# A change to a kernel

A Trainium2 kernel in raw Bass for eight cores. Each change is traced through the code before it is run; then its result is given, and at the end why.

## The inputs

From the reference program:

~~~python
kernel_name = 'mk_sandwich_d1_jaxref_1024_717a54'
~~~

The reference program's inputs, by name, type and shape, before any split over the cores:

~~~text
L0_attn_x: float32 [8, 4096, 1024]
L0_attn_norm1_w: float32 [1024]
L0_attn_norm1_b: float32 [1024]
L0_attn_gate_w: float32 [1024, 2048]
L0_attn_gate_b: float32 [2048]
L0_attn_state_w: float32 [1024, 1024]
L0_attn_state_b: float32 [1024]
L0_attn_out_w: float32 [1024, 1024]
L0_attn_out_b: float32 [1024]
L0_attn_norm2_w: float32 [1024]
L0_attn_norm2_b: float32 [1024]
L0_attn_mlp_w1: float32 [1024, 4096]
L0_attn_mlp_b1: float32 [4096]
L0_attn_mlp_w2: float32 [4096, 1024]
L0_attn_mlp_b2: float32 [1024]
L0_ffn_router_w: float32 [1024, 8]
L0_ffn_router_b: float32 [8]
L0_ffn_sw1: float32 [1024, 2048]
L0_ffn_sb1: float32 [2048]
L0_ffn_sw2: float32 [2048, 1024]
L0_ffn_sb2: float32 [1024]
L0_ffn_rw1: float32 [8, 1024, 2048]
L0_ffn_rb1: float32 [8, 2048]
L0_ffn_rw2: float32 [8, 2048, 1024]
L0_ffn_rb2: float32 [8, 1024]
~~~

## The kernel

This version passes the check below. Parts that the changes do not touch are left out, as marked.

~~~python
import numpy as np
from contextlib import ExitStack
import concourse.bass as bass
import concourse.mybir as mybir
from concourse.bass_utils import run_bass_kernel_spmd
F32 = mybir.dt.float32
BF16 = mybir.dt.bfloat16
I32 = mybir.dt.int32
AF = mybir.ActivationFunctionType
ALU = mybir.AluOpType
AX = mybir.AxisListType
D = 1024
DC = 8
TT = 512
TC = 4
HM = 4096
HF = 2048
# ... lines 18 to 41 stand in the diff
    dx = nc.dram_tensor("x", [S, D], F32, kind="ExternalInput")
    dy = nc.dram_tensor("y", [S, D], F32, kind="ExternalOutput")
# ... lines 44 to 57 left out
    d_id = nc.dram_tensor("ident_f32", [128, 128], F32, kind="ExternalInput")
    d_bconst = nc.dram_tensor("bconst", [128, 512], BF16, kind="ExternalInput")
    d_slot0 = nc.dram_tensor("slot0", [NSL, 2], I32, kind="ExternalInput")
# ... lines 61 to 67 stand in the diff
    ec1 = [nc.dram_tensor(f"ec1{h}", [NE * 128, 8192], BF16, kind="Internal") for h in "ab"]
    ec2 = [nc.dram_tensor(f"ec2{h}", [NE * 128, 8192], BF16, kind="Internal") for h in "ab"]
    sc1 = nc.dram_tensor("sc1", [128, 8 * HF], BF16, kind="Internal")
    sc2 = nc.dram_tensor("sc2", [128, 16 * D], BF16, kind="Internal")
    yd = nc.dram_tensor("yd", [NT, 128, 4096], BF16, kind="Internal")
    x1d = nc.dram_tensor("x1d", [S, D], F32, kind="Internal")
# ... lines 74 to 78 left out
    sb = lambda n, s, d=F32: ctx.enter_context(nc.sbuf_tensor(n, s, d))
    ident = sb("ident", [128, 128])
    bconst = sb("bconst_s", [128, 512], BF16)
    identb, tri, ones128 = bconst[:, 0:128], bconst[:, 128:256], bconst[:, 256:384]
    ones_b = bconst[0:1, 256:384]
    iotas = sb("iotas_s", [128, 64])
    IO_E, IO_E4, IO_P, IO_J = 0, 8, 16, 20
    rowsb = sb("rowsb", [1, 2048 + 16], BF16)
    rb2all = sb("rb2all", [NE + 1, 1024], BF16)
    w2kT = sb("w2kT", [NE + 1, S], BF16)
    routw = sb("routw", [128, 64], BF16)
    colsb = sb("colsb", [128, 128])
    CB_STATE, CB_GATE, CB_MLP1, CB_SB1 = 0, 8, 24, 56
# ... lines 92 to 95 left out
    hcol = sb("hcol", [128, 16])
    stx = sb("stx", [128, 48])
# ... lines 98 to 103 stand in the diff
    r01 = sb("r01", [128, 8])
    rr = sb("rr", [128, 4])
# ... lines 106 to 113 left out
    tmp = sb("tmp", [128, 32])
    w2k = sb("w2k", [128, 32])
    mb = sb("mb", [128, 32], BF16)
    runb = sb("runb", [128, 8])
# ... lines 118 to 134 left out
    at = lambda n, off, s, d=F32: nc.alloc_sbuf_tensor_at(n, s, d, offset=A0 + off * K)
    GW = at("GW", 0, [128, 16384], BF16)
    STW = at("STW", 32, [128, 8192], BF16)
    X0 = [at("X0a", 48, [128, 4096]), at("X0b", 64, [128, 4096])]
    Ftn = at("Ftn", 80, [128, 4096])
# ... lines 140 to 144 left out
    DR = [at(f"DR{i}", 144 + 2 * i, [128, 512]) for i in range(2)]
    Bys = [at(f"Bys{i}", 152 + 8 * i, [128, 4096], BF16) for i in range(2)]
# ... lines 147 to 160 stand in the diff
           [at("EW1ba", 48, [128, 8192], BF16), at("EW1bb", 64, [128, 8192], BF16)]]
    EW2 = [[at("EW2aa", 32, [128, 8192], BF16), at("EW2ab", 112, [128, 8192], BF16)],
# ... lines 163 to 165 left out
    RB = [at(f"RB{i}", 148 + i, [128, 16]) for i in range(2)]
    HE = [at(f"HE{i}", 152 + 8 * i, [128, 16 * GT], BF16) for i in range(2)]
# ... lines 168 to 170 left out
    HS = [at("HS0", 32, [128, 8192], BF16), at("HS1", 112, [128, 8192], BF16)]
    AC = [at(f"AC{i}", 80 + 4 * i, [128, D]) for i in range(4)]
# ... lines 173 to 186 stand in the diff
        c_pt0 c_pt1 c_pt2 c_xg0 c_xg1 c_w10a c_w10b c_w11a c_w11b c_w20a c_w20b c_w21a c_w21b
        c_f1a c_f1b c_f2a c_f2b
# ... lines 189 to 191 left out
    sm = {n: ctx.enter_context(nc.semaphore(n)) for n in names}
# ... lines 193 to 197 left out
    rows_t = lambda d, t: d.ap()[t * TT:(t + 1) * TT, :].rearrange("(tc p) f -> p tc f", p=128)
    fold = lambda buf: buf[:, :].rearrange("p (tc f) -> p tc f", f=D)
    chunk = lambda d, c: d.ap()[c * 128:(c + 1) * 128, :]
    on = lambda ap: bass.IndirectOffsetOnAxis(ap=ap, axis=0)
# ... lines 202 to 213 stand in the diff
    convs = [(ec[h].ap()[e * 128:(e + 1) * 128, :].rearrange("p (c n) -> p c n", n=1024),
              kcn(dw["rw1"].ap()[e], 0, h * 1024, 1024) if ec is ec1 else kcn(dw["rw2"].ap()[e], h * 1024, 0, 1024))
             for e in range(NE) for ec in (ec1, ec2) for h in range(2)]
# ... lines 217 to 221 left out
    def sync_program(q):
        q.dma_start(ident[:, :], d_id.ap()).then_inc(sm["c_id"], 16)
        q.dma_start(fold(X0[0]), rows_t(dx, 0)).then_inc(c_x[0], 16)
# ... lines 225 to 231 left out
        q.dma_start(Bys[0][:, 0:2 * D].bitcast(F32), dw["state_b"].ap()).then_inc(sm["c_sb"], 16)
        q.dma_start(sld.ap(), d_slot0.ap()).then_inc(sm["c_sl0"], 16)
        for t in range(NT):
            if t + 2 < NT:
                q.wait_ge(sm["v_tn"], t + 1)
                q.dma_start(fold(X0[t % 2]), rows_t(dx, t + 2)).then_inc(c_x[t % 2], 16)
            else:
                q.wait_ge(sm["v_tn"], t + 1)
                q.dma_start(fold(M[t % 2]), rows_t(dx, t % 2)).then_inc(sm[f"c_m{t % 2}"], 16)
            if t >= 1:
                q.wait_ge(sm["v_scan"], 8 * t)
# ... lines 243 to 303 stand in the diff
                q.wait_ge(sm["p_sh"], 16 * (t - 1))
            q.dma_start(XL[t % 2][:, :], xtd.ap()[t]).then_inc(sm[f"c_xl{t % 2}"], 16)
# ... lines 306 to 343 left out
    def gpsimd_program(g):
        def cast(i):
            dst, source = convs[i]
            g.dma_start(dst, source).then_inc(sm[f"c_cv{i // 4}"], 16)
# ... lines 348 to 365 left out
        for t in range(NT - 1):
            g.wait_ge(sm["p_state"], 16 * t + 1)
            if t < 2:
                for i in range(9 * t, 9 * t + 9):
                    src, k0, n0 = man[i]
                    g.dma_start(wcache.ap()[i].rearrange("p (c n) -> p c n", n=512),
                                kcn(dw[src].ap(), k0, n0, 512)).then_inc(sm["c_rc"], 16)
# ... lines 373 to 377 left out
        def scatter_ids(t):
            g.wait_ge(sm["v_idx"], t + 1)
            for n in range(TC * t, TC * t + TC):
                for i in range(2):
# ... lines 382 to 395 stand in the diff
        bound = g.to_reg(NE * 128 - 1)
        g.wait_ge(sm["c_sca"], 16 * 8 * NT)
# ... lines 398 to 417 left out
        def load_first(j, h):
# ... lines 419 to 425 stand in the diff
        def load_second(j, h):
            if j < 2:
                g.wait_ge(sm["v_tn4"], NT)
                g.wait_ge(sm["c_x1"], 16 * NT)
# ... lines 430 to 475 left out
    def tensor_program(pe):
        def piece(kind, t, i):
            g = RIDX[(kind, t, i)]
            pe.wait_ge(sm[f"c_r{g % NR}"], 16 * (g // NR + 1))
            return RS[g % NR]
# ... lines 481 to 515 left out
        def state(t, fo):
# ... lines 517 to 521 left out
            for which in range(2):
# ... lines 523 to 528 left out
                for kc in range(DC):
                    c0 = kc * 1024 + fo * 128
                    ins = pe.matmul(BK(4 + (2 * fo + which) % 4), STW[:, c0:c0 + 128],
# ... lines 532 to 605 stand in the diff
            pe.wait_ge(sm["v_fin"], 4 * (t + 1))
            for tc in range(TC):
                for kc in range(DC):
                    pe.matmul(BK(3)[:, tc * 8:tc * 8 + 8], xT[:, kc * 512 + tc * 128: kc * 512 + (tc + 1) * 128],
                              routw[:, kc * 8:(kc + 1) * 8], start=(kc == 0), stop=False)
                ins = pe.matmul(BK(3)[:, tc * 8:tc * 8 + 8], ones_b, rowsb[0:1, 2048:2048 + 8],
# ... lines 612 to 632 stand in the diff
        for fc in range(DC):
            tr1(0, fc)
        for t in range(NT):
# ... lines 636 to 642 left out
            for fo in range(8):
# ... lines 644 to 646 left out
                    tr1(t + 1, 5 + 2 * fo)
# ... lines 648 to 675 stand in the diff
        weights_t(NT - 1)
        tensor_experts(pe)
        tensor_shared(pe)
    def tensor_experts(pe):
        def transposed(j):
# ... lines 681 to 684 left out
            for q in range(2):
                if j >= 1:
                    pe.wait_ge(sm["a_he"], 16 * (j - 1) + 13 + q)
                for kk in range(4):
                    for h in range(2):
                        ins = pe.transpose(BKB(q)[:, kk * GT + h * 128:kk * GT + (h + 1) * 128],
# ... lines 691 to 734 left out
    def tensor_shared(pe):
# ... lines 736 to 749 left out
        for t in range(NT):
# ... lines 751 to 753 left out
            for tc in range(TC):
                for fh in range(2):
                    n = 8 * t + 2 * tc + fh
                    bk = 4 + n % 4
# ... lines 758 to 762 left out
                    pe.matmul(BK(bk), w2kT[:, t * TT + tc * 128:t * TT + (tc + 1) * 128],
                              rb2all[:, fh * 512:(fh + 1) * 512], start=False, stop=True).then_inc(sm["p_sw2"], 1)
    def scalar_program(s):
        def xnf(t, fc):
            s.wait_ge(sm["p_tr1"], 8 * t + fc + 1)
            s.activation(XNF[:, fc * 512:(fc + 1) * 512], BK(fc % 4), AF.Identity,
                         scale=colsb[:, CB_N1W + fc:CB_N1W + fc + 1],
                         bias=colsb[:, CB_N1B + fc:CB_N1B + fc + 1]).then_inc(sm["a_xnf"], 1)
# ... lines 771 to 785 stand in the diff
            xnf(0, fc)
        for t in range(NT):
            for fo in range(8):
                s.wait_ge(sm["p_gate"], 16 * t + fo + 1)
                s.activation(BK(fo % 4), BK(fo % 4), AF.Silu,
                             bias=colsb[:, CB_GATE + fo:CB_GATE + fo + 1]).then_inc(sm["a_silu"], 1)
            for fo in range(8):
                s.wait_ge(sm["p_gate"], 16 * t + 8 + fo + 1)
                s.activation(Bgg[:, fo * 512:(fo + 1) * 512], BK(fo % 4), AF.Silu,
                             bias=colsb[:, CB_GATE + 8 + fo:CB_GATE + 8 + fo + 1]).then_inc(sm["a_gg"], 1)
# ... lines 796 to 798 left out
            else:
                s.wait_ge(sm["v_scan"], 8 * t)
            s.activation(dtmp[:, :], BK(7), AF.Exp, bias=bbar[:, 0:1])
            s.drain()
            s.activation(drep[:, :], dtmp[:, :], AF.Ln, bias=1.0).then_inc(sm["a_ds"], 1)
            s.drain()
            s.activation(darep[:, :], drep[:, :], AF.Exp, scale=-1.0).then_inc(sm["a_da"], 1)
            if t + 1 < NT:
                s.wait_ge(sm["v_xg"], 8 * (t + 1))
# ... lines 808 to 828 stand in the diff
            if j >= 2:
                s.wait_ge(sm["p_e2"], 4 * (j - 1))
            for hc in range(16):
                s.wait_ge(sm["p_e1"], 16 * j + hc + 1)
                s.activation(HE[par][:, hc * GT:(hc + 1) * GT], BK(hc % 4)[:, 0:GT], AF.Gelu,
                             bias=RB[par][:, hc:hc + 1]).then_inc(sm["a_he"], 1)
        for t in range(NT):
            for hc in range(16):
                s.wait_ge(sm["p_sh"], 16 * t + hc + 1)
# ... lines 838 to 843 left out
    def vector_program(v):
        def newton(dst, var, n):
            v.tensor_scalar(nv[:, 0:n], var, EPS, None, ALU.add)
            v.drain()
            v.tensor_scalar(ni[:, 0:n], nv[:, 0:n].bitcast(I32), 1, None, ALU.logical_shift_right)
            v.drain()
            v.tensor_scalar(dst.bitcast(I32), ni[:, 0:n], -1.0, 1597463007.0, ALU.mult, ALU.add)
            v.drain()
            for _ in range(3):
                v.scalar_tensor_tensor(nt_[:, 0:n], dst, -0.5, dst, ALU.mult, ALU.mult)
                v.drain()
                v.tensor_tensor(nt_[:, 0:n], nt_[:, 0:n], nv[:, 0:n], ALU.mult)
                v.drain()
                v.scalar_tensor_tensor(dst, nt_[:, 0:n], 1.5, dst, ALU.add, ALU.mult)
                v.drain()
        def stats(src, st, mv):
            for tc in range(TC):
                for h in range(2):
                    v.bn_stats(st[:, tc * 12 + 6 * h: tc * 12 + 6 * h + 6],
                               src[:, tc * 1024 + 512 * h: tc * 1024 + 512 * (h + 1)])
            v.drain()
            aggregate(st, mv)
        def aggregate(st, mv):
            for tc in range(TC):
                v.bn_aggr(mv[:, tc * 2:tc * 2 + 2], st[:, tc * 12:tc * 12 + 12])
            v.drain()
        def normed(dst, src, mean, scale):
            for tc in range(TC):
                ins = v.tensor_scalar(dst[:, tc * 1024:(tc + 1) * 1024], src[:, tc * 1024:(tc + 1) * 1024],
                                      mean[tc], scale[tc], ALU.subtract, ALU.mult)
            return ins
        cols4 = lambda buf, c0, step=1: [buf[:, c0 + step * tc:c0 + step * tc + 1] for tc in range(TC)]
# ... lines 876 to 900 left out
        def normed0(t):
            if t >= 1:
                v.wait_ge(sm["p_tr1"], 8 * t)
            normed(Ftn, X0[t % 2], cols4(mean0, TC * t), cols4(r01, 4 * (t % 2))).then_inc(sm["v_tn"], 1)
        def to_bf16(t, fc):
# ... lines 906 to 966 stand in the diff
        v.memset(rb2all[:, :], 0.0)
# ... lines 968 to 972 left out
        for fc in range(DC):
            to_bf16(0, fc)
        for t in range(NT):
# ... lines 976 to 997 left out
            if t + 2 < NT:
# ... lines 999 to 1004 stand in the diff
                    if t >= 2:
# ... lines 1006 to 1011 stand in the diff
                                       ALU.add, ALU.mult).then_inc(sm["v_u"], 1)
                v.wait_ge(sm["p_state"], 16 * t + 2 * fo + 2)
                v.drain()
                v.scalar_tensor_tensor(DR[fo % 2][:, :], BK(4 + (2 * fo + 1) % 4), bias, UR[fo % 2][:, :],
                                       ALU.add, ALU.mult).then_inc(sm["v_dbu"], 1)
# ... lines 1017 to 1022 left out
                v.tensor_tensor_scan(Bys[par][:, fo * 512:(fo + 1) * 512], darep[:, :], DR[fo % 2][:, :], init,
                                     ALU.mult, ALU.add).then_inc(sm["v_scan"], 1)
            v.drain()
# ... lines 1026 to 1048 stand in the diff
        vector_tables(v)
        vector_experts(v)
        vector_shared(v, newton)
    def vector_routing(v):
        g3 = lambda buf: buf[:, 0:32].rearrange("p (c e) -> p c e", e=NE)
        per_c = lambda buf, c0: buf[:, c0:c0 + TC].unsqueeze(2).to_broadcast([128, TC, NE])
        per_e = lambda buf, c0: buf[:, c0:c0 + NE].unsqueeze(1).to_broadcast([128, TC, NE])
# ... lines 1056 to 1066 left out
        def logits_max(t):
            lg = BK(3)[:, 0:32].rearrange("p (c e) -> p c e", e=NE)
            v.wait_ge(sm["p_rt"], t + 1)
            v.reduce_max(smr[:, 0:4], lg, axis=AX.X)
            v.drain()
            v.tensor_tensor(g3(px), lg, per_c(smr, 0), ALU.subtract).then_inc(sm["v_sub"], 1)
        def routed(t):
            w1c = wts[:, TC * t:TC * t + TC]
            w2c = wts[:, NCH + TC * t:NCH + TC * t + TC]
            v.wait_ge(sm["a_exp"], t + 1)
            v.reduce_sum(smr[:, 4:8], g3(px), axis=AX.X)
            v.drain()
            v.reciprocal(smr[:, 8:12], smr[:, 4:8])
            v.drain()
            v.tensor_tensor(g3(px), g3(px), per_c(smr, 8), ALU.mult)
            v.drain()
            first_of_max(px, w1c, tmp, oh1)
            v.scalar_tensor_tensor(px[:, :], oh1[:, :], -2.0, px[:, :], ALU.mult, ALU.add)
            v.drain()
            first_of_max(px, w2c, tmp, oh2)
            v.tensor_tensor(mb[:, :], oh1[:, :], oh2[:, :], ALU.add).then_inc(sm["v_mb"], 1)
            if t >= 1:
                v.wait_ge(sm["p_wt"], t)
            v.tensor_tensor(g3(w2k), g3(oh1), w1c.unsqueeze(2).to_broadcast([128, TC, NE]), ALU.mult)
            v.tensor_tensor(g3(tmp), g3(oh2), w2c.unsqueeze(2).to_broadcast([128, TC, NE]), ALU.mult)
# ... lines 1092 to 1102 stand in the diff
            v.reduce_sum(smr[:, 16:20], g3(oh1), axis=AX.X)
            v.reduce_sum(smr[:, 20:24], g3(oh2), axis=AX.X)
            v.drain()
            v.tensor_copy(ridx[:, TC * t:TC * t + TC], smr[:, 16:20])
            v.tensor_copy(ridx[:, NCH + TC * t:NCH + TC * t + TC], smr[:, 20:24]).then_inc(sm["v_idx"], 1)
# ... lines 1108 to 1252 left out
def kernel(**inputs):
    S = inputs["L0_attn_x"].shape[1]
# ... lines 1255 to 1260 left out
~~~

## The check

Each version is built for the chip and then run in the instruction-level simulator with its race detector on. The run must end, and the outputs must be finite and agree with the reference within bounds. A version can fail by a data race, a semaphore race, a deadlock, NaN or inf, wrong values, a read of memory that it has not written, or a refusal by the build. The simulator fills memory that was never written with NaN and refuses most reads of bytes that still belong to an earlier tile.

## Change 1, to the kernel above

~~~diff
--- before.py
+++ after.py
@@ -18,24 +18,28 @@
 NE = 8
 EPS = 1e-5
 GT = 256
-NR = 5
+NR = 4
 FAR = 1 << 20
 def _ring_pieces():
     man = [("out_w", 0, nh * 512) for nh in range(2)]
     man += [("mlp_w1", 0, q * 512) for q in range(8)]
     man += [("mlp_w2", kq * 1024, fh * 512) for fh in range(2) for kq in range(4)]
     return man
-def _ring_order(NT):
+def _ring_order(NP):
     order = [("out", 0, nh) for nh in range(2)]
-    for t in range(NT):
-        order += [("mlp1", t, q) for q in range(8)]
-        if t + 1 < NT:
-            order += [("out", t + 1, nh) for nh in range(2)]
-        order += [("mlp2", t, i) for i in range(8)]
+    for p in range(NP):
+        order += [("mlp1", p, q) for q in range(4)]
+        order += [("mlp2", p, i) for i in (0, 1, 4, 5)]
+        order += [("mlp1", p, q) for q in (4, 5)]
+        if p + 1 < NP:
+            order += [("out", p + 1, nh) for nh in range(2)]
+        order += [("mlp1", p, q) for q in (6, 7)]
+        order += [("mlp2", p, i) for i in (2, 3, 6, 7)]
     return order
 def build(S):
     NT = S // TT
     NCH = S // 128
+    NP = NT // 2
     NG = (2 * S) // GT + NE - 1
     NSL = NE * S + NG * GT
     nc = bass.Bass("TRN2", target_bir_lowering=False)
@@ -61,7 +65,7 @@
     d_pairs = nc.dram_tensor("pairs", [128, 4 * NCH], I32, kind="ExternalInput")
     d_iota = nc.dram_tensor("iotas", [128, 64], F32, kind="ExternalInput")
     man = _ring_pieces()
-    ring = _ring_order(NT)
+    ring = _ring_order(NP)
     RIDX = {k: g for g, k in enumerate(ring)}
     NPIECE = len(man)
     wcache = nc.dram_tensor("wcache", [NPIECE, 128, 4096], BF16, kind="Internal")
@@ -98,6 +102,11 @@
     sta = sb("sta", [128, 48])
     mvx = sb("mvx", [128, 8])
     mva = sb("mva", [128, 8])
+    stb = sb("stb", [128, 48])
+    sty = sb("sty", [128, 48])
+    stz = sb("stz", [128, 48])
+    mvb = sb("mvb", [128, 8])
+    rn = [sb(f"rn{i}", [128, 4]) for i in range(2)]
     mean0 = sb("mean0", [128, NCH])
     r0 = sb("r0", [128, NCH])
     r1 = sb("r1", [128, 4])
@@ -147,14 +156,16 @@
     drep = at("drep", 168, [128, 512])
     darep = at("darep", 170, [128, 512])
     dtmp = at("dtmp", 172, [128, 512])
-    RS = [at(f"RS{i}", 8 * i if i < 4 else 112, [128, 4096], BF16) for i in range(NR)]
+    RS = [at(f"RS{i}", 8 * i, [128, 4096], BF16) for i in range(NR)]
     H1 = [at("H1a", 32, [128, 8192], BF16), at("H1b", 136, [128, 8192], BF16)]
-    M = [at("M0", 48, [128, 4096]), at("M1", 64, [128, 4096])]
-    XB = at("XB", 96, [128, 4096])
-    x2T = at("x2T", 120, [128, 4096], BF16)
+    M = [at(f"M{i}", o, [128, 4096]) for i, o in enumerate((48, 64, 96, 152))]
+    Ftn2 = at("Ftn2", 80, [128, 4096])
+    XB = [at("XB", 80, [128, 4096]), at("XBz", 48, [128, 4096])]
+    x2T = [at("x2Ta", 112, [128, 4096], BF16), at("x2Tb", 120, [128, 4096], BF16)]
     xT = at("xT", 128, [128, 4096], BF16)
-    ysL = [at(f"ysL{i}", 152 + 8 * i, [128, 4096], BF16) for i in range(2)]
     tn4 = at("tn4", 168, [128, 4096], BF16)
+    ys0 = [at("ys0a", 152, [128, 4096], BF16), at("ys0b", 112, [128, 4096], BF16)]
+    ysn = [at("ysna", 128, [128, 4096], BF16), at("ysnb", 168, [128, 4096], BF16)]
     t3 = at("t3", 152, [128, NG * 8])
     t4 = at("t4", 154, [128, NG * 8])
     EW1 = [[at("EW1aa", 0, [128, 8192], BF16), at("EW1ab", 16, [128, 8192], BF16)],
@@ -173,14 +184,16 @@
     XR = [at(f"XR{i}", 96 + 4 * i, [128, D]) for i in range(3)]
     GA = [at(f"GA{i}", o, [128, D]) for i, o in enumerate((108, 128, 132, 136, 140, 144, 168, 172))]
     XL = [at("XL0", 160, [128, 4096], BF16), at("XL1", 152, [128, 4096], BF16)]
-    h1 = lambda c, o0, o1: H1[c // 16][:, (c % 16) * 512 + o0:(c % 16) * 512 + o1]
+    h1 = lambda side, c, o0, o1: H1[side][:, (c % 16) * 512 + o0:(c % 16) * 512 + o1]
+    xb = lambda t: XB[1] if t == NT - 1 else XB[0]
+    ysl = lambda t: ys0[t] if t < 2 else ysn[t % 2]
     psum = ctx.enter_context(nc.psum_tensor("pall", [128, 4096], F32))
     BK = lambda i: psum[:, 512 * i:512 * (i + 1)]
     BKB = lambda i: psum[:, 512 * i:512 * (i + 1)].bitcast(BF16)
     names = """c_id c_col c_qb c_qgb c_sl0 c_g0 c_g1 c_g2 c_g3 c_s0 c_s1 c_x0 c_x1l c_ys0 c_ys1
-        c_rc c_r0 c_r1 c_r2 c_r3 c_r4 c_m0 c_m1 c_xb c_yl0 c_yl1 c_x1 c_xn c_xt c_sca c_sb
+        c_rc c_r0 c_r1 c_r2 c_r3 c_m0 c_m1 c_m2 c_m3 c_xb c_xbz c_yl0 c_yl1 c_x1 c_xn c_xt c_sca c_sb
         c_cv0 c_cv1 c_cv2 c_cv3 c_cv4 c_cv5 c_cv6 c_cv7 c_cv8
-        p_tr1 p_gate p_delta p_state p_out p_tr2 p_h1 p_m2k p_mlp p_tr3 p_rt p_rank p_wt
+        p_tr1 p_gate p_delta p_state p_out p_tr2 p_h1 p_mlp p_tr3 p_rt p_rank p_wt
         a_xnf a_silu a_gg a_ds a_da a_x2 a_h1 a_exp a_wt
         v_bbar v_wbar v_tn v_xnb v_xg v_u v_dbu v_scan v_mid v_tn2 v_bout v_x1 v_tn4 v_fin
         v_sub v_mb v_w2k v_idx v_one v_tab0 v_tab
@@ -202,12 +215,12 @@
     kcn = lambda d, r0_, c0, n: d[r0_:r0_ + 1024, c0:c0 + n].rearrange("(c p) n -> p c n", p=128)
     PNO = {"out": 0, "mlp1": 2, "mlp2": 10}
     def piece_used(g):
-        kind, t, i = ring[g]
+        kind, p, i = ring[g]
         if kind == "out":
-            return sm["p_out"], 8 * t + 4 * i + 4
+            return sm["p_out"], 16 * p + 8 + 4 * i + 4
         if kind == "mlp1":
-            return sm["p_h1"], 32 * t + 4 * i + 4
-        return sm["p_m2k"], 8 * t + i + 1
+            return sm["p_h1"], 64 * p + 8 * i + 8
+        return sm["p_mlp"], 32 * p + 16 * (i % 4 // 2) + 8 + 4 * (i // 4) + 4
     cols = [(CB_STATE, "state_b_c", 8), (CB_GATE, "gate_b_c", 16), (CB_MLP1, "mlp_b1_c", 32), (CB_SB1, "sb1_c", 16),
             (CB_N1W, "n1w_c", 8), (CB_N1B, "n1b_c", 8), (CB_N2W, "n2w_c", 8), (CB_N2B, "n2b_c", 8)]
     NQB, NCOL, NQGB = 16 * 3, 16 * len(cols), 16 * 6
@@ -243,61 +256,81 @@
                 q.dma_start(yd.ap()[t - 1], Bys[(t - 1) % 2][:, :]).then_inc(sm[f"c_ys{(t - 1) % 2}"], 16)
         q.wait_ge(sm["c_ys0"], 16 * (NT // 2))
         q.wait_ge(sm["v_xg"], 8 * (NT - 1) + 1)
-        q.dma_start(ysL[0][:, :], yd.ap()[0]).then_inc(sm["c_yl0"], 16)
+        q.dma_start(ysl(0)[:, :], yd.ap()[0]).then_inc(sm["c_yl0"], 16)
         q.wait_ge(sm["c_rc"], 16 * NPIECE)
-        for g, (kind, t, i) in enumerate(ring):
+        for g, (kind, p, i) in enumerate(ring):
             if g == 0:
                 q.wait_ge(sm["p_gate"], 16 * NT)
-            elif g == NR - 1:
-                q.wait_ge(sm["p_delta"], NT)
             if g >= NR:
                 q.wait_ge(*piece_used(g - NR))
             q.dma_start(RS[g % NR][:, :], wcache.ap()[PNO[kind] + i]).then_inc(sm[f"c_r{g % NR}"], 16)
-            if g == NR - 1:
-                q.wait_ge(sm["v_xg"], 8 * NT)
-                q.dma_start(fold(XB), rows_t(dx, 0)).then_inc(sm["c_xb"], 16)
-            elif g == NR + 1:
-                q.wait_ge(sm["v_scan"], 8 * NT)
-                q.dma_start(yd.ap()[NT - 1], Bys[1][:, :]).then_inc(sm["c_ys1"], 16)
-                q.wait_ge(sm["c_ys1"], 16 * (NT // 2))
-                q.dma_start(ysL[1][:, :], yd.ap()[1]).then_inc(sm["c_yl1"], 16)
+            if g == 1:
+                q.wait_ge(sm["p_delta"], NT)
+                q.wait_ge(sm["c_ys1"], 16)
+                q.dma_start(ysl(1)[:, :], yd.ap()[1]).then_inc(sm["c_yl1"], 16)
             if g >= NR:
                 moves(q, *ring[g - NR])
         sync_last(q)
-    def moves(q, kind, t, i):
-        if kind == "out" and i == 1 and t >= 1 and t + 1 < NT:
-            q.wait_ge(sm["p_out"], 8 * t + 8)
-            q.dma_start(ysL[(t + 1) % 2][:, :], yd.ap()[t + 1]).then_inc(sm[f"c_yl{(t + 1) % 2}"], 16)
-        if kind == "mlp1" and t >= 1 and i == 2:
-            leave_x1(q, t - 1)
-        if kind == "mlp1" and t >= 1 and i == 4:
-            leave_norm(q, t - 1)
-        if kind == "mlp1" and t >= 1 and i == 7:
-            leave_xt(q, t - 1)
+    def moves(q, kind, p, i):
+        a, b = 2 * p, 2 * p + 1
+        if kind == "mlp1" and i == 0 and p == 0:
+            q.wait_ge(sm["v_scan"], 8 * NT)
+            q.dma_start(yd.ap()[NT - 1], Bys[1][:, :]).then_inc(sm["c_ys1"], 16)
+            q.wait_ge(sm["v_xg"], 8 * NT)
+            q.dma_start(fold(M[2]), rows_t(dx, 2)).then_inc(sm["c_m2"], 16)
+            q.wait_ge(sm["c_ys1"], 16 * (NT // 2))
+            q.wait_ge(sm["p_out"], 8)
+            q.dma_start(fold(M[3]), rows_t(dx, 3)).then_inc(sm["c_m3"], 16)
+        if kind == "mlp1" and i == 0 and p >= 1:
+            leave_x1(q, a - 2)
+        if kind == "mlp1" and i == 1 and p >= 1:
+            leave_norm(q, a - 2)
+        if kind == "mlp1" and i == 3:
+            if p >= 1:
+                leave_xt(q, a - 2)
+                leave_x1(q, b - 2)
+                leave_norm(q, b - 2)
+                leave_xt(q, b - 2)
+            if p + 1 < NP:
+                if p >= 1:
+                    q.wait_ge(sm["c_xn"], 16 * a)
+                    q.wait_ge(sm["p_tr3"], 4 * a)
+                q.dma_start(ysl(b + 2)[:, :], yd.ap()[b + 2]).then_inc(sm["c_yl1"], 16)
+                if p >= 1:
+                    q.wait_ge(sm["c_xt"], 16 * a)
+                    q.wait_ge(sm["p_rt"], a)
+                q.dma_start(ysl(a + 2)[:, :], yd.ap()[a + 2]).then_inc(sm["c_yl0"], 16)
+        if kind == "mlp1" and i == 7:
+            if p + 1 < NP:
+                q.wait_ge(sm["p_tr2"], 8 * (b + 3))
+            q.dma_start(fold(xb(a)), rows_t(dx, a)).then_inc(sm["c_xb"], 16)
+            if p + 1 == NP:
+                q.dma_start(fold(xb(b)), rows_t(dx, b)).then_inc(sm["c_xbz"], 16)
     def leave_x1(q, t):
         q.wait_ge(sm["v_x1"], t + 1)
-        q.dma_start(rows_t(x1d, t), fold(XB)).then_inc(sm["c_x1"], 16)
-        if t + 2 < NT:
-            q.dma_start(fold(M[t % 2]), rows_t(dx, t + 2)).then_inc(sm[f"c_m{t % 2}"], 16)
+        q.dma_start(rows_t(x1d, t), fold(xb(t))).then_inc(sm["c_x1"], 16)
+        if t + 4 < NT:
+            q.dma_start(fold(M[t % 4]), rows_t(dx, t + 4)).then_inc(sm[f"c_m{t % 4}"], 16)
     def leave_norm(q, t):
         q.wait_ge(sm["v_tn4"], t + 1)
         q.dma_start(rows_t(xnd, t), fold(tn4)).then_inc(sm["c_xn"], 16)
-        if t + 1 < NT:
+        if t % 2 == 0 and t + 2 < NT:
             q.wait_ge(sm["c_x1"], 16 * (t + 1))
-            q.dma_start(fold(XB), rows_t(dx, t + 1)).then_inc(sm["c_xb"], 16)
+            q.dma_start(fold(xb(t + 1)), rows_t(dx, t + 1)).then_inc(sm["c_xb"], 16)
     def leave_xt(q, t):
         q.wait_ge(sm["v_fin"], 4 * (t + 1))
         q.dma_start(xtd.ap()[t], xT[:, :]).then_inc(sm["c_xt"], 16)
     def sync_last(q):
         q.wait_ge(sm["c_cv0"], 64)
-        q.wait_ge(sm["p_mlp"], 8 * NT)
+        q.wait_ge(sm["p_mlp"], 32 * NP)
         for h in range(2):
             q.dma_start(EW1[0][h][:, :], ec1[h].ap()[0:128, :]).then_inc(c_f1[h], 16)
         for h in range(2):
             q.dma_start(EW2[0][h][:, :], ec2[h].ap()[0:128, :]).then_inc(c_f2[h], 16)
-        leave_x1(q, NT - 1)
-        leave_norm(q, NT - 1)
-        leave_xt(q, NT - 1)
+        for t in (NT - 2, NT - 1):
+            leave_x1(q, t)
+            leave_norm(q, t)
+            leave_xt(q, t)
         q.wait_ge(sm["c_xt"], 16 * NT)
         def load_tile(t):
             if t >= 2:
@@ -382,14 +415,18 @@
                     k = i * NCH + n
                     g.indirect_dma_start(out=sld.ap(), out_offset=on(ridx[:, k:k + 1]),
                                          in_=pairs[:, 2 * k:2 * k + 2], in_offset=None).then_inc(sm["c_sca"], 16)
-        for t in range(NT):
-            g.wait_ge(sm["p_h1"], 32 * t + 16)
-            cast(15 + 2 * t)
-            cast(16 + 2 * t)
-            if t == 0:
-                cast(31)
-            if t >= 1:
-                scatter_ids(t - 1)
+        for p in range(NP):
+            for k in range(4):
+                g.wait_ge(sm["p_h1"], 64 * p + 16 * k + 8)
+                if 4 * p + k < 15:
+                    cast(15 + 4 * p + k)
+                if p == 0 and k in (1, 3):
+                    cast(30 + k // 2)
+                if p >= 1 and k == 2:
+                    scatter_ids(2 * p - 2)
+            if p >= 1:
+                scatter_ids(2 * p - 1)
+        scatter_ids(NT - 2)
         scatter_ids(NT - 1)
         gpsimd_experts(g, cast)
     def gpsimd_experts(g, cast):
@@ -419,7 +456,8 @@
             if j >= 2:
                 g.wait_ge(sm["p_e1"], 16 * (j - 2) + 8 * (h + 1))
             else:
-                g.wait_ge(sm["v_x1"], NT)
+                g.wait_ge(sm["v_tn4"], NT)
+                g.wait_ge(sm["c_x1"], 16 * NT)
             g.indirect_dma_start(out=EW1[j % 2][h][:, :], out_offset=None, in_=ec1[h].ap(),
                                  in_offset=on(widx[:, j:j + 1]),
                                  bounds_check=bound, oob_is_err=False).then_inc(c_w1[j % 2][h], 16)
@@ -532,74 +570,84 @@
                                     (Bgg if which else Bxg)[:, kc * 512:(kc + 1) * 512],
                                     start=(kc == 0), stop=(kc == DC - 1))
                 ins.then_inc(sm["p_state"], 1)
-        def out(t):
-            pe.wait_ge(sm[f"c_yl{t % 2}"], 16 * (t // 2 + 1))
+        def out(p, side):
+            t = 2 * p + side
+            pe.wait_ge(sm[f"c_yl{side}"], 16 * (p + 1))
             for nh in range(2):
-                ws = piece("out", t, nh)
+                ws = piece("out", p, nh)
                 for tc in range(TC):
                     n = 4 * nh + tc
                     if n >= 2:
                         pe.wait_ge(sm["v_mid"], 8 * t + n - 2 + 1)
                     elif t == 0:
                         pe.wait_ge(sm["a_gg"], 8 * NT)
-                    elif n == 0:
-                        pe.wait_ge(sm["a_x2"], 8 * t)
-                        if t >= 3:
-                            pe.wait_ge(sm["a_wt"], t - 2)
-                    elif t >= 2:
-                        pe.wait_ge(sm["v_sub"], t - 1)
+                    elif side == 1:
+                        pe.wait_ge(sm["v_mid"], 8 * t - 1 + n)
+                    elif p >= 2:
+                        pe.wait_ge(sm["v_fin"], 4 * t - 8)
                     for kc in range(DC):
-                        pe.matmul(BK(2 + n % 2), ysL[t % 2][:, kc * 512 + tc * 128: kc * 512 + (tc + 1) * 128],
+                        pe.matmul(BK(2 + n % 2), ysl(t)[:, kc * 512 + tc * 128: kc * 512 + (tc + 1) * 128],
                                   ws[:, kc * 512:(kc + 1) * 512], start=(kc == 0), stop=False)
                     pe.matmul(BK(2 + n % 2), ones_b, rowsb[0:1, nh * 512:(nh + 1) * 512],
                               start=False, stop=True).then_inc(sm["p_out"], 1)
         def tr2(t):
             pe.wait_ge(sm["v_tn2"], t + 1)
+            pe.wait_ge(sm["v_mid"], 8 * (t + 2 - t % 2))
+            if t >= 2:
+                pe.wait_ge(sm["a_h1"], 32 * (t - t % 2))
             if t >= 1:
-                pe.wait_ge(sm["a_h1"], 32 * t)
+                pe.wait_ge(sm["a_x2"], 8 * t)
             for fc in range(DC):
                 if fc >= 3:
                     pe.wait_ge(sm["a_x2"], 8 * t + fc - 3 + 1)
                 for tcj in range(TC):
                     ins = pe.transpose(BK(fc % 3)[:, tcj * 128:(tcj + 1) * 128],
-                                       Ftn[:, tcj * 1024 + fc * 128: tcj * 1024 + (fc + 1) * 128], ident[:, :])
+                                       Ftn2[:, tcj * 1024 + fc * 128: tcj * 1024 + (fc + 1) * 128], ident[:, :])
                 ins.then_inc(sm["p_tr2"], 1)
-        def mlp1(t, q):
-            ws = piece("mlp1", t, q)
+        def mlp1(p, q):
+            ws = piece("mlp1", p, q)
             if q == 0:
-                pe.wait_ge(sm["a_x2"], 8 * (t + 1))
-            for fl in range(4):
-                hc = 4 * q + fl
-                if hc >= 2:
-                    pe.wait_ge(sm["a_h1"], 32 * t + hc - 2 + 1)
-                for kc in range(DC):
-                    ins = pe.matmul(BK(hc % 2), ws[:, kc * 512 + fl * 128:kc * 512 + (fl + 1) * 128],
-                                    x2T[:, kc * 512:(kc + 1) * 512], start=(kc == 0), stop=(kc == DC - 1))
-                ins.then_inc(sm["p_h1"], 1)
-        def mlp2(t, fh):
-            if fh == 0:
-                pe.wait_ge(sm["a_h1"], 32 * (t + 1))
-                if t >= 1:
-                    pe.wait_ge(sm["v_fin"], 4 * t)
-            for kq in range(4):
-                ws = piece("mlp2", t, 4 * fh + kq)
-                for tc in range(TC):
-                    if fh == 1 and kq == 0:
-                        pe.wait_ge(sm["v_bout"], 8 * t + tc + 1)
-                    for k in range(8):
-                        ins = pe.matmul(BK(4 + tc), h1(8 * kq + k, tc * 128, (tc + 1) * 128),
-                                        ws[:, k * 512:(k + 1) * 512], start=(kq == 0 and k == 0), stop=False)
-                ins.then_inc(sm["p_m2k"], 1)
+                pe.wait_ge(sm["a_x2"], 16 * (p + 1))
+            for side in range(2):
+                for fl in range(4):
+                    n = 64 * p + 8 * q + 4 * side + fl
+                    if n >= 2:
+                        pe.wait_ge(sm["a_h1"], n - 1)
+                    for kc in range(DC):
+                        ins = pe.matmul(BK(n % 2), ws[:, kc * 512 + fl * 128:kc * 512 + (fl + 1) * 128],
+                                        x2T[side][:, kc * 512:(kc + 1) * 512], start=(kc == 0), stop=(kc == DC - 1))
+                    ins.then_inc(sm["p_h1"], 1)
+        def mlp2(p, hh, side, fh):
+            bank = 0 if p == NP - 1 and hh == 1 and side == 1 and fh == 1 else 4
+            ws = [piece("mlp2", p, 4 * fh + 2 * hh + k) for k in range(2)]
+            pe.wait_ge(sm["a_h1"], 64 * p + 32 * hh + 28 + 4 * side)
             for tc in range(TC):
-                pe.matmul(BK(4 + tc), ones_b, rowsb[0:1, 1024 + fh * 512:1024 + (fh + 1) * 512],
-                          start=False, stop=True).then_inc(sm["p_mlp"], 1)
+                n = 32 * p + 16 * hh + 8 * side + 4 * fh + tc
+                if bank == 4 and n >= 4:
+                    pe.wait_ge(sm["v_bout"], n - 3)
+                if bank == 4 and n % 16 == 0 and p >= 1:
+                    pe.wait_ge(sm["v_fin"], 4 * (2 * p - 1))
+                if bank == 4 and n % 32 == 16 and p >= 1:
+                    pe.wait_ge(sm["a_wt"], 2 * p)
+                for k in range(16):
+                    last = hh == 0 and k == 15
+                    ins = pe.matmul(BK(bank + tc), h1(side, k, tc * 128, (tc + 1) * 128),
+                                    ws[k // 8][:, (k % 8) * 512:(k % 8 + 1) * 512], start=(k == 0), stop=last)
+                if hh == 1:
+                    ins = pe.matmul(BK(bank + tc), ones_b, rowsb[0:1, 1024 + fh * 512:1024 + (fh + 1) * 512],
+                                    start=False, stop=True)
+                ins.then_inc(sm["p_mlp"], 1)
         def tr3(t):
+            bank = 4 * (1 - t % 2)
             pe.wait_ge(sm["v_tn4"], t + 1)
+            pe.wait_ge(sm["v_bout"], 16 * (t + 1 + (1 - t % 2)))
+            if t % 2:
+                pe.wait_ge(sm["v_sub"], t)
             for i in range(4):
                 for fc in (2 * i, 2 * i + 1):
                     for tcj in range(TC):
                         o = (fc % 2) * 512 + tcj * 128
-                        ins = pe.transpose(BKB(4 + i)[:, o:o + 128],
+                        ins = pe.transpose(BKB(bank + i)[:, o:o + 128],
                                            tn4[:, tcj * 1024 + fc * 128: tcj * 1024 + (fc + 1) * 128], identb)
                 ins.then_inc(sm["p_tr3"], 1)
         def router(t):
@@ -612,21 +660,20 @@
                                 start=False, stop=True)
             ins.then_inc(sm["p_rt"], 1)
         def rank(t):
+            bk = 4 if t % 2 else 2
             pe.wait_ge(sm["v_mb"], t + 1)
             for c in range(TC):
                 for b in range(c):
-                    pe.matmul(BK(3)[:, c * 8:c * 8 + 8], ones128, mb[:, b * 8:b * 8 + 8], start=(b == 0), stop=False)
-                pe.matmul(BK(3)[:, c * 8:c * 8 + 8], tri, mb[:, c * 8:c * 8 + 8], start=(c == 0), stop=True)
+                    pe.matmul(BK(bk)[:, c * 8:c * 8 + 8], ones128, mb[:, b * 8:b * 8 + 8], start=(b == 0), stop=False)
+                pe.matmul(BK(bk)[:, c * 8:c * 8 + 8], tri, mb[:, c * 8:c * 8 + 8], start=(c == 0), stop=True)
             for c in range(TC):
-                ins = pe.matmul(BK(3)[:, 32:40], ones128, mb[:, c * 8:c * 8 + 8], start=(c == 0), stop=(c == TC - 1))
+                ins = pe.matmul(BK(bk)[:, 32:40], ones128, mb[:, c * 8:c * 8 + 8], start=(c == 0), stop=(c == TC - 1))
             ins.then_inc(sm["p_rank"], 1)
         def weights_t(t):
+            bk = 5 if t % 2 else 1
             pe.wait_ge(sm["v_w2k"], t + 1)
-            pe.wait_ge(sm["a_x2"], 8 * min(t + 3, NT))
-            if t >= 1:
-                pe.wait_ge(sm["a_wt"], t)
             for tc in range(TC):
-                ins = pe.transpose(BK(2)[0:8, tc * 128:(tc + 1) * 128], w2k[:, tc * 8:tc * 8 + 8], ident[:, :])
+                ins = pe.transpose(BK(bk)[0:8, tc * 128:(tc + 1) * 128], w2k[:, tc * 8:tc * 8 + 8], ident[:, :])
             ins.then_inc(sm["p_wt"], 1)
         pe.wait_ge(sm["c_id"], 16)
         pe.wait_ge(sm["v_tn"], 1)
@@ -648,28 +695,53 @@
                 if not more and fo == 3:
                     pe.wait_ge(sm["c_qb"], NQB)
                     pe.wait_ge(sm["c_qgb"], NQGB)
-                    out(0)
+                    out(0, 0)
+                    out(0, 1)
         tr2(0)
-        for t in range(NT):
-            for q in range(5):
-                mlp1(t, q)
-            if t >= 1:
-                tr3(t - 1)
-            mlp1(t, 5)
-            mlp1(t, 6)
-            if t >= 1:
-                router(t - 1)
-            mlp1(t, 7)
-            if t + 1 < NT:
-                out(t + 1)
-            mlp2(t, 0)
-            if t >= 1:
-                rank(t - 1)
-            if t + 1 < NT:
-                tr2(t + 1)
-            mlp2(t, 1)
-            if t >= 1:
-                weights_t(t - 1)
+        tr2(1)
+        for p in range(NP):
+            pa, pb, na, nb = 2 * p - 2, 2 * p - 1, 2 * p + 2, 2 * p + 3
+            mlp1(p, 0)
+            mlp1(p, 1)
+            if p >= 1:
+                tr3(pa)
+            mlp1(p, 2)
+            if p >= 1:
+                router(pa)
+            mlp1(p, 3)
+            mlp2(p, 0, 0, 0)
+            if p >= 1:
+                tr3(pb)
+            mlp2(p, 0, 0, 1)
+            if p >= 1:
+                router(pb)
+            mlp2(p, 0, 1, 0)
+            if p >= 1:
+                rank(pa)
+                weights_t(pa)
+            mlp2(p, 0, 1, 1)
+            mlp1(p, 4)
+            mlp1(p, 5)
+            if p >= 1:
+                rank(pb)
+                weights_t(pb)
+            if p + 1 < NP:
+                out(p + 1, 0)
+                out(p + 1, 1)
+            mlp1(p, 6)
+            mlp1(p, 7)
+            mlp2(p, 1, 0, 0)
+            if p + 1 < NP:
+                tr2(na)
+            mlp2(p, 1, 0, 1)
+            if p + 1 < NP:
+                tr2(nb)
+            mlp2(p, 1, 1, 0)
+            mlp2(p, 1, 1, 1)
+        tr3(NT - 2)
+        router(NT - 2)
+        rank(NT - 2)
+        weights_t(NT - 2)
         tr3(NT - 1)
         router(NT - 1)
         rank(NT - 1)
@@ -771,15 +843,26 @@
         def to_x2(t):
             for fc in range(DC):
                 s.wait_ge(sm["p_tr2"], 8 * t + fc + 1)
-                s.activation(x2T[:, fc * 512:(fc + 1) * 512], BK(fc % 3), AF.Identity,
+                s.activation(x2T[t % 2][:, fc * 512:(fc + 1) * 512], BK(fc % 3), AF.Identity,
                              scale=colsb[:, CB_N2W + fc:CB_N2W + fc + 1],
                              bias=colsb[:, CB_N2B + fc:CB_N2B + fc + 1]).then_inc(sm["a_x2"], 1)
+        def gelus(p, q):
+            for side in range(2):
+                for fl in range(4):
+                    n = 64 * p + 8 * q + 4 * side + fl
+                    hc = 4 * q + fl
+                    if n == 4:
+                        s.wait_ge(sm["v_scan"], 8 * NT)
+                    s.wait_ge(sm["p_h1"], n + 1)
+                    s.activation(h1(side, hc, 0, 512), BK(n % 2), AF.Gelu,
+                                 bias=colsb[:, CB_MLP1 + hc:CB_MLP1 + hc + 1]).then_inc(sm["a_h1"], 1)
         def exp_logits(t):
             s.wait_ge(sm["v_sub"], t + 1)
             s.activation(px[:, :], px[:, :], AF.Exp).then_inc(sm["a_exp"], 1)
         def keep_weights(t):
             s.wait_ge(sm["p_wt"], t + 1)
-            s.activation(w2kT[0:8, t * TT:(t + 1) * TT], BK(2)[0:8, :], AF.Identity).then_inc(sm["a_wt"], 1)
+            s.activation(w2kT[0:8, t * TT:(t + 1) * TT], BK(5 if t % 2 else 1)[0:8, :],
+                         AF.Identity).then_inc(sm["a_wt"], 1)
         s.wait_ge(sm["c_col"], NCOL)
         s.wait_ge(sm["v_one"], 1)
         for fc in range(DC):
@@ -808,21 +891,26 @@
                 for fc in range(DC):
                     xnf(t + 1, fc)
         to_x2(0)
-        for t in range(NT):
-            for hc in range(32):
-                if t == 0 and hc == 16:
-                    s.wait_ge(sm["v_scan"], 8 * NT)
-                s.wait_ge(sm["p_h1"], 32 * t + hc + 1)
-                s.activation(h1(hc, 0, 512), BK(hc % 2), AF.Gelu,
-                             bias=colsb[:, CB_MLP1 + hc:CB_MLP1 + hc + 1]).then_inc(sm["a_h1"], 1)
-            if t >= 1:
-                exp_logits(t - 1)
-            if t + 1 < NT:
-                to_x2(t + 1)
-            if t >= 1:
-                keep_weights(t - 1)
-        exp_logits(NT - 1)
-        keep_weights(NT - 1)
+        to_x2(1)
+        for p in range(NP):
+            for q in range(4):
+                gelus(p, q)
+            if p >= 1:
+                exp_logits(2 * p - 2)
+                exp_logits(2 * p - 1)
+                keep_weights(2 * p - 2)
+            for q in range(4, 6):
+                gelus(p, q)
+            if p >= 1:
+                keep_weights(2 * p - 1)
+            for q in range(6, 8):
+                gelus(p, q)
+            if p + 1 < NP:
+                to_x2(2 * p + 2)
+                to_x2(2 * p + 3)
+        for t in (NT - 2, NT - 1):
+            exp_logits(t)
+            keep_weights(t)
         for j in range(NG):
             par = j % 2
             s.wait_ge(sm[f"c_rb{par}"], 16 * (j // 2 + 1))
@@ -906,61 +994,72 @@
             v.wait_ge(sm["a_xnf"], 8 * t + fc + 1)
             v.tensor_copy(Bxn[:, fc * 512:(fc + 1) * 512], XNF[:, fc * 512:(fc + 1) * 512]).then_inc(sm["v_xnb"], 1)
         def residual(t):
-            v.wait_ge(sm[f"c_m{t % 2}"], 16 * (t // 2 + 1))
-            normed(M[t % 2], M[t % 2], cols4(mean0, TC * t), cols4(r0, TC * t))
+            v.wait_ge(sm[f"c_m{t % 4}"], 16 * (t // 4 + 1))
+            normed(M[t % 4], M[t % 4], cols4(mean0, TC * t), cols4(r0, TC * t))
             v.drain()
         def after_out(t):
-            m = M[t % 2]
+            m, st, mv = M[t % 4], (sta, stb)[t % 2], (mva, mvb)[t % 2]
             for n in range(8):
                 nh, tc = n // 4, n % 4
                 o = tc * 1024 + nh * 512
                 v.wait_ge(sm["p_out"], 8 * t + n + 1)
                 v.tensor_tensor(m[:, o:o + 512], BK(2 + n % 2), m[:, o:o + 512], ALU.add).then_inc(sm["v_mid"], 1)
                 v.drain()
-                v.bn_stats(sta[:, tc * 12 + 6 * nh:tc * 12 + 6 * nh + 6], m[:, o:o + 512])
-            v.drain()
-            aggregate(sta, mva)
-            newton(rr[:, :], mva[:, 1:8:2], 4)
+                v.bn_stats(st[:, tc * 12 + 6 * nh:tc * 12 + 6 * nh + 6], m[:, o:o + 512])
+            v.drain()
+            aggregate(st, mv)
+            newton(rn[t % 2][:, :], mv[:, 1:8:2], 4)
+        def normed2(t):
             if t >= 1:
                 v.wait_ge(sm["p_tr2"], 8 * t)
             else:
                 v.wait_ge(sm["p_tr1"], 8 * NT)
-            normed(Ftn, m, cols4(mva, 0, 2), cols4(rr, 0)).then_inc(sm["v_tn2"], 1)
-        def after_mlp(t, fh):
-            m = M[t % 2]
+            if t % 2 == 0 and t >= 2:
+                v.wait_ge(sm["c_x1"], 16 * (t - 2))
+            normed(Ftn2, M[t % 4], cols4((mva, mvb)[t % 2], 0, 2), cols4(rn[t % 2], 0)).then_inc(sm["v_tn2"], 1)
+        def after_mlp(p, hh, side, fh):
+            t = 2 * p + side
+            m, st = M[t % 4], (stx, sty)[side]
+            bank = 0 if p == NP - 1 and hh == 1 and side == 1 and fh == 1 else 4
             for tc in range(TC):
                 o = tc * 1024 + fh * 512
-                v.wait_ge(sm["p_mlp"], 8 * t + 4 * fh + tc + 1)
-                v.tensor_tensor(m[:, o:o + 512], BK(4 + tc), m[:, o:o + 512], ALU.add).then_inc(sm["v_bout"], 1)
-            v.drain()
-            for tc in range(TC):
-                o = tc * 1024 + fh * 512
-                v.bn_stats(stx[:, tc * 12 + 6 * fh:tc * 12 + 6 * fh + 6], m[:, o:o + 512])
-            v.drain()
+                v.wait_ge(sm["p_mlp"], 32 * p + 16 * hh + 8 * side + 4 * fh + tc + 1)
+                v.tensor_tensor(m[:, o:o + 512], BK(bank + tc), m[:, o:o + 512], ALU.add).then_inc(sm["v_bout"], 1)
+            v.drain()
+            if hh == 1:
+                for tc in range(TC):
+                    o = tc * 1024 + fh * 512
+                    v.bn_stats(st[:, tc * 12 + 6 * fh:tc * 12 + 6 * fh + 6], m[:, o:o + 512])
+                v.drain()
         def leave(t):
-            m = M[t % 2]
-            aggregate(stx, mvx)
+            m, x1 = M[t % 4], xb(t)
+            aggregate((stx, sty)[t % 2], mvx)
             newton(rr[:, :], mvx[:, 1:8:2], 4)
             normed(m, m, cols4(mvx, 0, 2), cols4(rr, 0))
             v.drain()
-            v.wait_ge(sm["c_xb"], 16 * (t + 1))
+            if t == NT - 1:
+                v.wait_ge(sm["c_xbz"], 16)
+            else:
+                v.wait_ge(sm["c_xb"], 16 * (t + 1))
             for tc in range(TC):
-                ins = v.tensor_tensor(XB[:, tc * 1024:(tc + 1) * 1024], XB[:, tc * 1024:(tc + 1) * 1024],
+                ins = v.tensor_tensor(x1[:, tc * 1024:(tc + 1) * 1024], x1[:, tc * 1024:(tc + 1) * 1024],
                                       m[:, tc * 1024:(tc + 1) * 1024], ALU.add)
             ins.then_inc(sm["v_x1"], 1)
             v.drain()
-            stats(XB, sta, mva)
-            newton(rr[:, :], mva[:, 1:8:2], 4)
+            stats(x1, stz, mvx)
+            newton(rr[:, :], mvx[:, 1:8:2], 4)
             if t >= 1:
                 v.wait_ge(sm["c_xn"], 16 * t)
                 v.wait_ge(sm["p_tr3"], 4 * t)
-            normed(tn4, XB, cols4(mva, 0, 2), cols4(rr, 0)).then_inc(sm["v_tn4"], 1)
+            normed(tn4, x1, cols4(mvx, 0, 2), cols4(rr, 0)).then_inc(sm["v_tn4"], 1)
+        def to_xt(t):
             if t >= 1:
                 v.wait_ge(sm["c_xt"], 16 * t)
                 v.wait_ge(sm["p_rt"], t)
+            bank = 4 * (1 - t % 2)
             for i in range(4):
                 v.wait_ge(sm["p_tr3"], 4 * t + i + 1)
-                v.tensor_copy(xT[:, i * 1024:(i + 1) * 1024], BKB(4 + i)).then_inc(sm["v_fin"], 1)
+                v.tensor_copy(xT[:, i * 1024:(i + 1) * 1024], BKB(bank + i)).then_inc(sm["v_fin"], 1)
             v.drain()
         logits_max, routed, ranked = vector_routing(v)
         v.memset(w2kT[:, :], 1.0)
@@ -999,6 +1098,7 @@
                 stats0(t + 2)
             if t == NT - 1:
                 residual(0)
+                residual(1)
             for fo in range(8):
                 if fo == 0:
                     v.wait_ge(sm["a_ds"], t + 1)
@@ -1006,6 +1106,8 @@
                         v.wait_ge(sm[f"c_ys{par}"], 16 * (t // 2))
                 if fo == 4 and t == NT - 1:
                     after_out(0)
+                    normed2(0)
+                    after_out(1)
                 bias = colsb[:, CB_STATE + fo:CB_STATE + fo + 1]
                 v.wait_ge(sm["p_state"], 16 * t + 2 * fo + 1)
                 v.scalar_tensor_tensor(UR[fo % 2][:, :], BK(4 + (2 * fo) % 4), bias, drep[:, :],
@@ -1026,23 +1128,51 @@
             if t + 1 < NT:
                 v.tensor_copy(hcol[:, par * 8:par * 8 + 8], Bys[par][:, 511:4096:512])
                 v.drain()
-        for t in range(NT):
-            if t >= 1:
-                after_mlp(t - 1, 1)
-                leave(t - 1)
-            if t + 1 < NT:
-                residual(t + 1)
-            if t >= 1:
-                logits_max(t - 1)
-            if t + 1 < NT:
-                after_out(t + 1)
-            if t >= 1:
-                routed(t - 1)
-            after_mlp(t, 0)
-            if t >= 1:
-                ranked(t - 1)
-        after_mlp(NT - 1, 1)
+        normed2(1)
+        for p in range(NP):
+            a, b, pa, pb = 2 * p, 2 * p + 1, 2 * p - 2, 2 * p - 1
+            if p >= 1:
+                to_xt(pa)
+                leave(pb)
+                logits_max(pa)
+            after_mlp(p, 0, 0, 0)
+            if p >= 1:
+                routed(pa)
+                to_xt(pb)
+            after_mlp(p, 0, 0, 1)
+            if p >= 1:
+                logits_max(pb)
+            after_mlp(p, 0, 1, 0)
+            if p >= 1:
+                ranked(pa)
+                routed(pb)
+            after_mlp(p, 0, 1, 1)
+            if p + 1 < NP:
+                residual(a + 2)
+                residual(b + 2)
+            if p >= 1:
+                ranked(pb)
+            if p + 1 < NP:
+                after_out(a + 2)
+                normed2(a + 2)
+                after_out(b + 2)
+            after_mlp(p, 1, 0, 0)
+            if p + 1 < NP:
+                normed2(b + 2)
+            after_mlp(p, 1, 0, 1)
+            if p + 1 < NP:
+                after_mlp(p, 1, 1, 0)
+                leave(a)
+            else:
+                leave(a)
+                after_mlp(p, 1, 1, 0)
+            after_mlp(p, 1, 1, 1)
+        to_xt(NT - 2)
         leave(NT - 1)
+        logits_max(NT - 2)
+        routed(NT - 2)
+        ranked(NT - 2)
+        to_xt(NT - 1)
         logits_max(NT - 1)
         routed(NT - 1)
         ranked(NT - 1)
@@ -1092,11 +1222,12 @@
             v.drain()
             v.tensor_tensor(w2k[:, :], w2k[:, :], tmp[:, :], ALU.add).then_inc(sm["v_w2k"], 1)
         def ranked(t):
+            bk = BK(4 if t % 2 else 2)
             v.wait_ge(sm["p_rank"], t + 1)
             v.drain()
-            v.tensor_tensor(g3(tmp), BK(3)[:, 0:32].rearrange("p (c e) -> p c e", e=NE), per_e(runb, 0), ALU.add)
-            v.drain()
-            v.tensor_tensor(runb[:, :], BK(3)[:, 32:40], runb[:, :], ALU.add)
+            v.tensor_tensor(g3(tmp), bk[:, 0:32].rearrange("p (c e) -> p c e", e=NE), per_e(runb, 0), ALU.add)
+            v.drain()
+            v.tensor_tensor(runb[:, :], bk[:, 32:40], runb[:, :], ALU.add)
             v.tensor_tensor(oh1[:, :], oh1[:, :], tmp[:, :], ALU.mult)
             v.tensor_tensor(oh2[:, :], oh2[:, :], tmp[:, :], ALU.mult)
             v.drain()
~~~

### Trace

1. Hunks in order.
- Constants and ring: `NR` 5→4; the order runs over pairs p.
- Buffers: new stats buffers, four M (48, 64, 96, 152), Ftn2 and XB[0] at 80, XBz at 48, x2T[2] at 112/120, ys0 at 152/112, ysn at 128/168.
- Semaphores: c_m2, c_m3 and c_xbz added; c_r4 and p_m2k removed; `piece_used` recounted.
- Sync: ring loop, `moves`, `leave_*` and `sync_last`.
- GpSimd: casts and scatters by quarter pair; `load_first` waits on v_tn4 and c_x1.
- PE: out, tr2, mlp1 on banks 0/1, mlp2 on banks 4-7 (once 0-3), tr3 on 4-7 or 0-3, rank on bank 2 or 4, weights_t on bank 1 or 5, and a new order.
- ACT: x2T sides, `gelus`, `keep_weights` on bank 1 or 5.
- Vector: paired accumulation, `to_xt`, `normed2`, `ranked` on bank 2 or 4.

2. Sizes. Old casts were 15+2t and 16+2t plus 31. New casts are 15+4p+k while 4p+k<15, plus 30 and 31. Both reach 15..31 when NT=8, NP=4. That value comes from the counts.

3. Ring counts. `mlp1` piece i serves both sides: eight p_h1 increments, 64 per pair, so `64 * p + 8 * i + 8` is its last use. `mlp2` piece i=5, with hh=0, fh=1, is last used by side 1: 16·0+8+4+4=16, so `p_mlp` 32p+16 is right. `out` piece i is last used on side 1 at 16p+8+4i+4. With NR=4, does the PE ever need a fifth piece before sync frees a slot? `moves` for mlp1 i=3 runs at g=index+4, when mlp2 pieces 0, 1, 4, 5 are already issued. Its waits on v_fin, p_tr3 and p_rt need tr3(pb) and router(pb), which lie between those mlp2 calls. This place does not block. For i=7, `p_tr2 >= 8*(b+3)` needs tr2(nb) after mlp2(p,1,0,1), and its four pieces are issued too.

4. Early buffers. ys0b at 112 waits on p_delta NT. It also waits `c_ys1 >= 16`: could yd[1], yd[3] and yd[5] mix in that count? Vector waits `c_ys{par}` at 16*(t//2) before reusing Bys, and the store of yd[3] waits for v_scan, so these stores are serial. M[3] covers Bys and ys0a; it waits for all c_ys1 counts and p_out 8. H1b's first writer, n=4, waits for v_scan 8*NT. x2Ta over ys0b is written only after tr2(0), behind out(0,1) on PE. These close.

5. ysn over xT and tn4: for p≥1 the loads wait on c_xn 16a, p_tr3 4a, c_xt 16a and p_rt a. The next tn4 write, in leave(a), follows after_out(b+2), which needs out(p+1,1). Closed by vector program order behind `p_out`.

6. Bank 1, first trip p=1, pa=0. PE runs mlp2(1,0,1,0), rank(0), weights_t(0), mlp2(1,0,1,1), mlp1(1,4). `weights_t` puts transposes in `BK(bk)[0:8, ...]` with bk=1. `keep_weights` reads bank 1 on ACT after `p_wt`. What keeps mlp1's next write of bank 1 behind that read? The next odd n is 64+33=97, and its wait is `a_h1 >= n - 1` = 96. ACT's gelus for q=0..3 at p=1 reach 64+32=96, and `keep_weights(2 * p - 2)` comes after them. So 96 may be reached before the read. n=98 waits for 97, a gelu behind keep_weights, but that is one matmul group too late. In mlp2(1,0,1,1), n=44..47: it waits for a_h1 96 and v_bout 41..44, never a_wt, since the `a_wt` line applies only where `n % 32 == 16`. `piece_used` names p_out, p_h1 and p_mlp only. No printed wait orders the matmul into bank 1 behind the ACT read.

7. Bank 4, same pair, pb=1. PE: mlp2(1,0,1,1) writes banks 4..7; then mlp1(1,4), mlp1(1,5), `rank(pb)`, `weights_t(pb)`. rank(1) uses `bk = 4` and waits only `v_mb >= 2`; its first matmul has start=True. Who reads bank 4 before that? Vector order is `ranked(pa)`, `routed(pb)`, `after_mlp(p, 0, 1, 1)`. The `v_mb` increment stands inside routed(pb), ahead of after_mlp, whose tc=0 does
`v.tensor_tensor(m[:, o:o + 512], BK(bank + tc), ...)` with bank 4.
So v_mb=2 says nothing about that read. The intervening mlp1 waits only for a_h1 and a ring piece, which involve no vector reading of bank 4. PE may overwrite columns 0..39 of bank 4 before or while vector adds them to M. A `v_bout` wait for 32p+13 would express the order; none is in `rank`.

8. Could another edge imply it? v_bout is waited on in mlp2 and tr3 only; mlp2(1,0,1,1) with n=44 asks v_bout ≥41, the previous group. weights_t(1) waits on v_w2k, also set inside routed(1), and writes bank 5, which after_mlp tc=1 reads. Sync's earlier waits, `p_rt >= a` and `c_xt >= 16a`, concern router and xT. No printed wait supplies the edge. The Trainium skill's PSUM page says two engines on one bank and quadrant at once raise a collision that hardware does not arbitrate, even on disjoint columns, so the missing order cannot be excused by addresses.

9. The even rank, pa: bank 2. It was last written by out, drained by v_mid, and in p≥2 by tr3(pb) on banks 0..3, whose reader to_xt(pb) precedes router(pb)'s `v_fin` wait. Bank 2 closes by `pe.wait_ge(sm["v_fin"], 4 * (t + 1))`.

10. XB at the last pair, p=NP-1. `leave_x1(q, b - 2)` stores x1 of tile 5 out of XB[0] on c_x1. For odd t, `leave_norm` has no c_x1 wait. Then mlp1 i=7 with `p + 1 == NP` skips the p_tr2 wait and loads `fold(xb(a))`, tile 6, into XB[0]. In earlier pairs normed2's wait `c_x1 >= 16*(t-2)` reaches sync through p_tr2; here there is no normed2. Both are sync DMAs, and the Trainium skill's DMA page says two DMAs on one queue are not ordered without a completion wait. This is a second kind of unordered pair, later in the run.

11. XBz over M[0]: tile 4 was the last user there, and leave_x1(4) waits for v_x1 5 before the XBz load. Closed.

12. Weighing. The change builds its own ordering for most aliases, but at p=1 it leaves bank 4 (rank(1) against after_mlp(1,0,1,1)), bank 5 likewise, and bank 1 (mlp1 n=97 against keep_weights(0)) unordered; later XB[0] too. The missing bank 4 edge exists on every schedule and could also spoil values, but with the race detector on, the unordered PSUM access should be met before any comparison with the reference. The forecast is a data race in PSUM.

Verdict before the run: it fails with a data race (chance of passing: 4 in 100).

### Result

The version failed with a data race.

~~~text
PsumBankConflict: PSUM bank conflict (core 0): PE WRITE(pall) and the earlier Activation READ(pall) both use PSUM bank 0, partitions 0-31, and nothing orders them: the earlier instruction is Activation instruction #343 and engine PE is only synchronized with Activation instructions through #342.
Prior Instruction I-28805 : ACT Activation out=[dt.bfloat16@H1b_66_set+7168:[[8192, 128], [1, 512]]] in=[dt.float32@pall_set:[[4096, 128], [1, 512]], dt.float32@colsb_set+38:[[128, 128], [1, 1]], 1, 0] func=ActivationFunctionType.Gelu  update:S[a_h1]++1
Current Instruction I-6629 :  PE Matmult out=[dt.bfloat16@pall_set:[[8192, 128], [1, 128]]] in=[dt.bfloat16@bconst_s_set:[[512, 128], [1, 128]], dt.bfloat16@tn4_77_set:[[4096, 128], [1, 128]]] start_tensor_calc=True stop_tensor_calc=True is_transpose=True tile_size=(128, 128) tile_position=(0, 0) 
~~~

## Trying a fix

PE's bf16 transpose of `tn4` into bank 0 is `tr3` with odd t. The ACT read has output `H1b`+7168 = 14·512 and bias `colsb`+38 = 24+14: gelu hc=14, side 1, n=64p+30. Before `tr3(pb)`, `mlp1` asks at most `a_h1` 64p+94-64, and `mlp2(p, 0, 0, 0)` 64p+28; that gelu gives 64p+31. The line `bank = 4 * (1 - t % 2)` set it off. `tr3` needs 64p+32, capped at 32·NT. The same slip stands elsewhere: the last `tr3` against `ranked` and `keep_weights` of NT-2; `mlp1` q=4 against `keep_weights`; odd `rank` and `weights_t` against `after_mlp`; the last pair's `mlp2` against `ranked`; and the XB reload against its store. Waits at the writers keep the change's order.

~~~diff
--- before.py
+++ after.py
@@ -304,4 +304,6 @@
             if p + 1 < NP:
                 q.wait_ge(sm["p_tr2"], 8 * (b + 3))
+            else:
+                q.wait_ge(sm["c_x1"], 16 * a)
             q.dma_start(fold(xb(a)), rows_t(dx, a)).then_inc(sm["c_xb"], 16)
             if p + 1 == NP:
@@ -609,4 +611,6 @@
             if q == 0:
                 pe.wait_ge(sm["a_x2"], 16 * (p + 1))
+            if q == 4 and p >= 1:
+                pe.wait_ge(sm["a_wt"], 2 * p - 1)
             for side in range(2):
                 for fl in range(4):
@@ -630,4 +634,5 @@
                 if bank == 4 and n % 32 == 16 and p >= 1:
                     pe.wait_ge(sm["a_wt"], 2 * p)
+                    pe.wait_ge(sm["v_idx"], 2 * p)
                 for k in range(16):
                     last = hh == 0 and k == 15
@@ -644,4 +649,8 @@
             if t % 2:
                 pe.wait_ge(sm["v_sub"], t)
+                pe.wait_ge(sm["a_h1"], 32 * min(t + 2, NT))
+                if t == NT - 1:
+                    pe.wait_ge(sm["v_idx"], t)
+                    pe.wait_ge(sm["a_wt"], t)
             for i in range(4):
                 for fc in (2 * i, 2 * i + 1):
@@ -663,4 +672,6 @@
             bk = 4 if t % 2 else 2
             pe.wait_ge(sm["v_mb"], t + 1)
+            if t % 2:
+                pe.wait_ge(sm["v_bout"], 16 * min(t + 2, NT))
             for c in range(TC):
                 for b in range(c):
~~~

Each new wait names the reader's own count: `a_h1` 96 at `tr3(1)`, `v_bout` 48 at `rank(1)`, `a_wt` 1 before n=96. The producers stand earlier in their engines' programs and need nothing from PE beyond the new wait, so no cycle shows. The caps at NT keep the tail reachable. The remaining risk is a stale count or alias in lines left out, such as a `p_mlp` wait in the expert loads, or an SBUF overlap with an unprinted buffer. Chance of passing: 72 in 100.

The patched version passed the check.

The run confirms that the patch cures the race; the patched version was not run on a chip. No hunk was tested alone. "Each new wait names the reader's own count" is false for `v_bout` 48: the readers of banks 4 and 5 give 45 and 46. Nor is it true of `v_idx`, which `ranked` raises some instructions after its reads of the bank. The `a_wt` wait also holds n=96, bank 0, which needs no such order. "The same slip" does not fit XB, a DMA read before a DMA write; its `c_x1` wait may be more order than needed.

## Why change 1 failed

The rule comes from the message, and the Trainium skill's PSUM page agrees: accesses of two engines to one bank and quadrant are not arbitrated and need an order. Before the change `tr3` transposed into `BKB(4 + i)`, while mlp1 and its gelus used banks 0 and 1. On a chip the 64 matmuls of `mlp2(1,0,0,0)` probably outlast the gelu, but nothing guarantees it; not run.

The trace in hindsight. The forecast of a PSUM race holds, by another pair than those it named. No step tested odd `tr3` on banks 0..3 against the gelus.

Step 9 is false: "in p≥2 by tr3(pb)". `tr3(1)` writes banks 0..3 already at p=1, and that is the failing instruction. "It was last written by out" is false too: `tr2(nb)`, after `out` in the previous pair, writes bank 2 through `BK(fc % 3)`, and mlp1's wait for a_x2 16(p+1) covers its reader. Step 9's closing v_fin wait still holds.

Steps 6 and 7 recount correctly. Their races come later, so the failing run never reached them; the patched version orders both, with a_wt 2p-1 and v_bout 16(t+2), 48 at t=1.

Step 10 overreaches with "unordered pair", and step 12 repeats it with "later XB[0] too". The pair is a read of XB[0], then a write, and within one ring a later packet's write comes after an earlier packet's read. Across engines nothing is ordered, but both DMAs move the same `fold` shape on the sync queue, so each partition's read and write probably share a ring. The patched version waits for c_x1 there, so its pass does not show whether the wait was needed.

To carry over. When a change moves a writer into PSUM banks that another engine reads, compare the last count of the reading engine that the writer has waited for with the count after the final read of each bank. Here the lagging n-1 wait of `mlp1` leaves the last two gelus uncovered.
